# A change to a kernel

A Trainium2 kernel in Tile for eight cores. Each change is traced through the code before it is run; then its result is given, and at the end why.

## The inputs

From the reference program:

~~~python
kernel_name = 'mk_seq_preln_d1_jaxref_r2_464dff'
~~~

The reference program's inputs, by name, type and shape, before any split over the cores:

~~~text
L0_attn_x: bfloat16 [8, 1024, 512]
L0_attn_Wd_q_w: bfloat16 [512, 256]
L0_attn_Wd_q_b: bfloat16 [256]
L0_attn_Wu_q_w: bfloat16 [256, 512]
L0_attn_Wu_q_b: bfloat16 [512]
L0_attn_Wq_r_w: bfloat16 [256, 512]
L0_attn_Wq_r_b: bfloat16 [512]
L0_attn_Wk_r_w: bfloat16 [512, 512]
L0_attn_Wk_r_b: bfloat16 [512]
L0_attn_Wd_kv_w: bfloat16 [512, 256]
L0_attn_Wd_kv_b: bfloat16 [256]
L0_attn_Wu_k_w: bfloat16 [256, 512]
L0_attn_Wu_k_b: bfloat16 [512]
L0_attn_Wu_v_w: bfloat16 [256, 512]
L0_attn_Wu_v_b: bfloat16 [512]
L0_attn_Wo_w: bfloat16 [512, 512]
L0_attn_Wo_b: bfloat16 [512]
L0_ffn_W_r: bfloat16 [512, 512]
L0_ffn_W_k: bfloat16 [512, 512]
L0_ffn_W_v: bfloat16 [512, 512]
L0_ffn_mu_r: bfloat16 [512]
L0_ffn_mu_k: bfloat16 [512]
~~~

## The kernel

This version passes the check below.

~~~python
import numpy as np
from concourse import mybir
BF = mybir.dt.bfloat16
F16 = mybir.dt.float16
F32 = mybir.dt.float32
I32 = mybir.dt.int32
AF = mybir.ActivationFunctionType
OP = mybir.AluOpType
AX = mybir.AxisListType
S, D, H, DH = 1024, 512, 16, 32
NT = S // 128
SCALE = float(1.0 / np.sqrt(528.0))
EPS = 1e-5
ALPHA = 3.6
SQRT_MAGIC = 0x1FBD1DF5
CHUNKS = [(0, 256), (256, 256), (512, 256), (768, 128), (896, 128)]
GROUPS = [1, 2, 3, 0]
PERIOD = 4
def input_shard_spec():
    return {"L0_attn_x": (("core_a", "core_b", "hbm"), None, None)}
def _tables():
    pos = np.arange(S, dtype=np.float32)[:, None]
    ids = np.arange(D // 2, dtype=np.float32)
    theta = (np.float32(10000.0) ** (-2.0 * ids) / (D // 2)).astype(np.float32)
    r = pos * theta[None, :]
    cos, sin = np.cos(r).astype(np.float32), np.sin(r).astype(np.float32)
    tab = np.zeros((128, S), np.float32)
    for i in range(16):
        tab[2 * i] = cos[:, i] - 1.0
        tab[2 * i + 1] = cos[:, i] - 1.0
        tab[32 + 2 * i] = -sin[:, i]
        tab[32 + 2 * i + 1] = sin[:, i]
    tab[64:] = tab[:64]
    fold = np.zeros((128, 2, 128), np.float32)
    for i in range(32):
        for k in range(2):
            fold[64 * k + i, k, i] = 1.0
            fold[64 * k + 32 + i, k, i] = 1.0
    ind = np.zeros((128, 128), np.float32)
    for p in range(128):
        b = (p // 32) ^ 1
        ind[p, 32 * b:32 * b + 32] = ALPHA * ALPHA
    return tab, fold, ind, np.eye(128, dtype=np.float32)
def kernel(tc, ins, outs):
    nc = tc.nc
    out = outs[0]
    I = lambda n: ins["L0_attn_" + n]
    npdt = lambda d: mybir.dt.np(d)
    tab, fold, ind, eye = _tables()
    tab_d = nc.inline_tensor(tab, name="rope_tab")
    fold_d = nc.inline_tensor(fold.astype(npdt(F16)), name="fold_tab")
    eyeh_d = nc.inline_tensor(eye.astype(npdt(F16)), name="eye_h")
    eyeb_d = nc.inline_tensor(eye.astype(npdt(BF)), name="eye_b")
    ind_d = nc.inline_tensor(ind, name="ind_tab")
    with (
        tc.sbuf_pool(name="const", bufs=1) as cp,
        tc.sbuf_pool(name="act", bufs=1) as ap,
        tc.sbuf_pool(name="work", bufs=2) as wp,
        tc.sbuf_pool(name="pexp", bufs=7) as pexp,
        tc.psum_pool(name="pss", bufs=2) as pss,
        tc.psum_pool(name="psa", bufs=2) as psa,
        tc.psum_pool(name="psx", bufs=2) as psx,
    ):
        x_sb = ap.tile([128, NT, D], BF, name="x_sb")
        xv = I("x")[0].rearrange("(t p) d -> p t d", p=128)
        def xload(t, n):
            nc.sync.dma_start(out=x_sb[:, t:t + n, :], in_=xv[:, t:t + n, :])
        def cload(shape, dt, src, name, eng=None):
            t = cp.tile(shape, dt, name=name)
            (eng or nc.sync).dma_start(out=t[:], in_=src)
            return t
        def wload(name, kt, n, eng=None):
            return cload([128, kt, n], BF, I(name).rearrange("(k p) n -> p k n", p=128), "w_" + name, eng)
        def bload(ap_, n, name, eng=None):
            return cload([128, n], BF, ap_.rearrange("(k p) -> p k", p=128), "b_" + name, eng)
        def tload(src, kt, name, eng):
            w = cp.tile([128, kt, 512], BF, name=name)
            for k in range(kt):
                eng.dma_start_transpose(w[:, k, :], src[:, k * 128:(k + 1) * 128])
            return w
        xload(0, 2)
        wdkvT = tload(I("Wd_kv_w"), 2, "wdkvT", nc.scalar)
        eyeh = cload([128, 128], F16, eyeh_d[:, :], "eyeh")
        wukv = cp.tile([128, 4, 512], BF, name="wukv")
        wuk, wuv = wukv[:, 0:2, :], wukv[:, 2:4, :]
        nc.scalar.dma_start(out=wuk, in_=I("Wu_k_w").rearrange("(k p) n -> p k n", p=128))
        xload(2, 2)
        eyeb = cload([128, 128], BF, eyeb_d[:, :], "eyeb")
        wkr = cp.tile([128, 4, 512], BF, name="wkr")
        nc.scalar.dma_start(out=wkr[:], in_=I("Wk_r_w").rearrange("(k p) n -> p k n", p=128))
        xload(4, 2)
        wdq = wload("Wd_q_w", 4, 256, nc.scalar)
        b_dq = bload(I("Wd_q_b"), 2, "dq", nc.scalar)
        xload(6, 2)
        wuqr = cp.tile([128, 4, 512], BF, name="wuqr")
        wuq, wqr = wuqr[:, 0:2, :], wuqr[:, 2:4, :]
        nc.sync.dma_start(out=wuq, in_=I("Wu_q_w").rearrange("(k p) n -> p k n", p=128))
        nc.sync.dma_start(out=wqr, in_=I("Wq_r_w").rearrange("(k p) n -> p k n", p=128))
        indt = cload([128, 128], F32, ind_d[:, :], "indt")
        b_uq = bload(I("Wu_q_b"), 4, "uq")
        b_qr = bload(I("Wq_r_b"), 4, "qr")
        wdkv = wload("Wd_kv_w", 4, 256)
        nc.sync.dma_start(out=wuv, in_=I("Wu_v_w").rearrange("(k p) n -> p k n", p=128))
        b_dkv = bload(I("Wd_kv_b"), 2, "dkv")
        b_uv = bload(I("Wu_v_b"), 4, "uv")
        b_o = cload([1, 512], BF, I("Wo_b")[None, :], "b_o")
        wo = wload("Wo_w", 4, 512)
        tabt = cload([128, S], F32, tab_d[:, :], "tabt")
        foldt = cload([128, 2, 128], F16, fold_d[:, :, :], "foldt")
        rbt = {}
        for nm in ("Wq_r_b", "Wk_r_b"):
            rbt[nm] = cload([1, 32], BF, I(nm)[0:32][None, :], "rbt" + nm)
        mu_r = bload(ins["L0_ffn_mu_r"], 4, "mur")
        mu_k = bload(ins["L0_ffn_mu_k"], 4, "muk")
        mhalf = cp.tile([128, 8], F32, name="mhalf")
        nc.gpsimd.memset(mhalf[:], -0.5)
        tiny = cp.tile([128, 8], F32, name="tiny")
        nc.gpsimd.memset(tiny[:], 0.0)
        nc.scalar.activation(tiny[:], tiny[:], AF.Exp)
        q_aug = ap.tile([128, 8, S], F16, name="q_aug")
        k_aug = ap.tile([128, 8, S], F16, name="k_aug")
        neg2 = float(np.array([-1.0, -1.0], np.float16).view(np.float32)[0])
        def aug_init(g, eng):
            for a in range(2):
                r0 = 64 * a + 32
                eng.memset(q_aug[r0:r0 + 32, 2 * g:2 * g + 2, :].bitcast(F32), 0.0)
                eng.memset(k_aug[r0:r0 + 32, 2 * g:2 * g + 2, :].bitcast(F32), neg2)
        onerow = cp.tile([1, 512], F16, name="onerow")
        v_aug = ap.tile([128, NT, H, 33], F16, name="v_aug")
        xnT = ap.tile([128, 4, S], F16, name="xnT", tag="ev0")
        xb = x_sb[:].bitcast(F16)
        xn2T = ap.tile([128, 4, 16 + S], F16, name="xn2T")
        rcall = ap.tile([128, 128], F32, name="rcall")
        wqS = cp.tile([128, 2, 512], F16, name="wqS")
        ctall = ap.tile([128, 4, S], F16, name="ctall", tag="ev1")
        ctq, ckv = ctall[:, 0:2, :], ctall[:, 2:4, :]
        wkE = cp.tile([128, 4, 512], F16, name="wkE")
        scn = [0]
        def scratch(shape=(128, 512), dt=F32):
            scn[0] += 1
            pool, tag = ((pss, "sc"), (psx, "px"), (psx, "px"), (pss, "sc"), (psx, "px"), (psa, "av"))[scn[0] % 5]
            return pool.tile(list(shape), dt, name="scr", tag=tag)
        GA = GROUPS[0]
        def fold(g, pre=False):
            p = (scratch() if pre else misc()).rearrange("p (c n) -> p c n", c=4)
            cs = slice(g * 128, g * 128 + 128)
            for c in range(4):
                for j in range(2):
                    nc.tensor.matmul(p[:, c, :], wdkvT[:, j, c * 128:(c + 1) * 128], wuk[:, j, cs], start=(j == 0), stop=False)
                nc.tensor.matmul(p[:, c, :], eyeb[:], wkr[:, c, cs], start=False, stop=True)
            if pre:
                nc.scalar.copy(wkE[:, :, cs], p[:])
            else:
                nc.vector.tensor_copy(wkE[:, :, cs], p[:])
        mv = ap.tile([128, NT, 2], F32, name="mv")
        ve1 = ap.tile([128, NT], F32, name="ve1")
        rs1 = ap.tile([128, NT], F32, name="rs1")
        def ln_stats(t, n):
            for u in range(t, t + n):
                st = wp.tile([128, 6], F32, name="st")
                nc.vector.bn_stats(st[:], x_sb[:, u, :])
                nc.vector.bn_aggr(mv[:, u, :], st[:])
            nc.vector.tensor_scalar_add(ve1[:, t:t + n], mv[:, t:t + n, 1], EPS)
            nc.gpsimd.tensor_tensor(rs1[:, t:t + n], ve1[:, t:t + n], mhalf[:, 0:n], op=OP.pow)
        xns = {}
        def ln_x(t):
            xn = wp.tile([128, D], F16, name="xn", bufs=4)
            nc.vector.tensor_scalar(xn[:], x_sb[:, t, :], mv[:, t, 0:1], rs1[:, t:t + 1], op0=OP.subtract, op1=OP.mult)
            xns[t] = xn
        def ln_t(t):
            xn = xns[t]
            pt = scratch((128, 4, 128), F16)
            for c in range(4):
                nc.tensor.transpose(pt[:, c, :], xn[:, c * 128:(c + 1) * 128], eyeh[:])
            nc.scalar.copy(xnT[:, :, t * 128:(t + 1) * 128], pt[:])
        bqv = cp.tile([128, 4], F32, name="bqv")
        bdt = cp.tile([128, 4], F32, name="bdt")
        bdf = {"q": bdt[:, 0:2], "kv": bdt[:, 2:4]}
        def bias_prep():
            for cs in (slice(GA * 128, GA * 128 + 128), slice(0, GA * 128), slice(GA * 128 + 128, 512)):
                if cs.stop > cs.start:
                    nc.gpsimd.tensor_tensor(wqS[:, :, cs], wuq[:, :, cs], wqr[:, :, cs], op=OP.add)
        kst_t, qst_t, ind_t, mean_t, rope_t = {}, {}, {}, {}, {}
        tailst = {"on": False, "n": 0}
        def misc(dt=F32):
            if tailst["on"]:
                tailst["n"] += 1
                if tailst["n"] % 2:
                    return pss.tile([128, 512], dt, name="pxs", tag="sc")
            return psx.tile([128, 512], dt, name="px", tag="px")
        def evac(o, p):
            if tailst["on"]:
                nc.scalar.copy(o, p)
            else:
                nc.vector.tensor_copy(o, p)
        def ct_unit(kind, m, half, new=misc, pre=False):
            w, dst, b = (wdq, ctq, b_dq) if kind == "q" else (wdkv, ckv, b_dkv)
            cols = slice(half * 512, (half + 1) * 512)
            p = new()
            for c in range(4):
                nc.tensor.matmul(p[:], w[:, c, m * 128:(m + 1) * 128], xnT[:, c, cols], start=(c == 0), stop=(c == 3))
            if pre and m == 0:
                nc.scalar.activation(dst[:, m, cols], p[:], AF.Identity, bias=bdf[kind][:, m:m + 1])
            else:
                nc.vector.tensor_scalar_add(dst[:, m, cols], p[:], bdf[kind][:, m:m + 1])
        def slots(dst, g, half):
            cols = slice(half * 512, (half + 1) * 512)
            return [dst[64 * (j % 2):64 * (j % 2) + 32, 2 * g + j // 2, cols] for j in range(4)]
        def k_unit(g, half, new=misc, pre=False):
            p = new()
            cols = slice(half * 512, (half + 1) * 512)
            extra = rope_t.get(half) if g == 0 else None
            for c in range(4):
                nc.tensor.matmul(p[:], wkE[:, c, g * 128:(g + 1) * 128], xnT[:, c, cols], start=(c == 0), stop=(c == 3 and extra is None))
            if extra is not None:
                nc.tensor.matmul(p[:], foldt[:, 1, :], extra[:], start=False, stop=True)
            if half == 0:
                st = wp.tile([128, 6], F32, name="kst")
                nc.vector.bn_stats(st[:], p[:])
                kmv = wp.tile([128, 3], F32, name="kmv", bufs=4)
                nc.vector.bn_aggr(kmv[:, 0:2], st[:])
                iv = wp.tile([128, 128], BF, name="iv", bufs=4)
                nc.vector.tensor_scalar(iv[:], indt[:], kmv[:, 1:2], None, op0=OP.mult)
                ind_t[g], mean_t[g] = iv, kmv
                nc.vector.tensor_scalar(kmv[:, 2:3], kmv[:, 0:1], -1.0, None, op0=OP.mult)
            kmv = mean_t[g]
            ks = wp.tile([128, 512], F16, name="ks")
            if pre:
                nc.scalar.activation(ks[:], p[:], AF.Identity, bias=kmv[:, 2:3])
            else:
                nc.vector.tensor_scalar(ks[:], p[:], kmv[:, 0:1], None, op0=OP.subtract)
            def put():
                for j, d in enumerate(slots(k_aug, g, half)):
                    if pre:
                        nc.vector.tensor_copy(d, ks[32 * j:32 * j + 32, :])
                    else:
                        nc.sync.dma_start(out=d, in_=ks[32 * j:32 * j + 32, :])
            if pre == "late":
                return put
            put()
        def q_unit(g, half, new=misc, pre=False):
            p = new()
            cols = slice(half * 512, (half + 1) * 512)
            extra = rope_t.get(half) if g == 0 else None
            for c in range(2):
                nc.tensor.matmul(p[:], wqS[:, c, g * 128:(g + 1) * 128], ctq[:, c, cols], start=(c == 0), stop=(c == 1 and extra is None))
            if extra is not None:
                nc.tensor.matmul(p[:], foldt[:, 0, :], extra[:], start=False, stop=True)
            sq = wp.tile([128, 512], BF, name="sq", bufs=2)
            qst_t[(g, half)] = sq
            qs = wp.tile([128, 512], F16, name="qs")
            if pre:
                nc.scalar.activation(qs[:], p[:], AF.Identity, bias=bqv[:, g:g + 1])
            else:
                nc.vector.tensor_scalar_add(qs[:], p[:], bqv[:, g:g + 1])
            nc.vector.tensor_tensor(sq[:], qs[:], qs[:], op=OP.mult)
            for j, d in enumerate(slots(q_aug, g, half)):
                if pre:
                    nc.vector.tensor_copy(d, qs[32 * j:32 * j + 32, :])
                else:
                    nc.sync.dma_start(out=d, in_=qs[32 * j:32 * j + 32, :])
        def m_unit(g, half, new=misc, pre=False, c0=0, c1=512):
            p = new()
            cs = slice(c0, c1)
            nc.tensor.matmul(p[:, cs], ind_t[g][:], qst_t[(g, half)][:, cs], start=True, stop=True)
            y = wp.tile([128, 512], I32, name="my", bufs=1)
            nc.vector.tensor_scalar(y[:, cs], p[:, cs].bitcast(I32), 1, None, op0=OP.logical_shift_right)
            nc.vector.tensor_scalar(y[:, cs], y[:, cs], float(SQRT_MAGIC), None, op0=OP.add)
            mr = wp.tile([128, 512], F16, name="mr", bufs=2)
            nc.vector.tensor_scalar(mr[:, cs], y[:, cs].bitcast(F32), 60000.0, None, op0=OP.min)
            cols = slice(half * 512 + c0, half * 512 + c1)
            for j in range(4):
                a, b = j % 2, 32 * (j ^ 1)
                d = q_aug[64 * a + 32:64 * a + 33, 2 * g + j // 2, cols]
                if not pre:
                    nc.sync.dma_start(out=d, in_=mr[b:b + 1, cs])
                elif j < 2 and c0 == 0:
                    nc.scalar.copy(d, mr[b:b + 1, cs])
                else:
                    nc.vector.tensor_copy(d, mr[b:b + 1, cs])
        def v_unit(g, half, new=misc):
            p = new()
            for i in range(4):
                t = 4 * half + i
                for c in range(2):
                    nc.tensor.matmul(p[:, i * 128:(i + 1) * 128], ckv[:, c, t * 128:(t + 1) * 128], wuv[:, c, g * 128:(g + 1) * 128],
                                     start=(c == 0), stop=(c == 1))
            nc.vector.tensor_copy(v_aug[:, 4 * half:4 * half + 4, 4 * g:4 * g + 4, 0:32], p.rearrange("p (i h d) -> p i h d", i=4, d=32))
        wrs, wT = {}, {}
        def rope_setup():
            wk0 = cp.tile([128, 4, 64], F16, name="wk0")
            wq0 = cp.tile([128, 2, 64], F16, name="wq0")
            br = cp.tile([1, 128], F16, name="br_all")
            def spread(dst, src, o):
                nc.gpsimd.tensor_copy(dst[:, :, o:o + 32], src)
                sv = src.rearrange("p k (i e) -> p k i e", e=2)
                dv = dst[:, :, o + 32:o + 64].rearrange("p k (i e) -> p k i e", e=2)
                nc.gpsimd.tensor_copy(dv[:, :, :, 0:1], sv[:, :, :, 1:2])
                nc.gpsimd.tensor_copy(dv[:, :, :, 1:2], sv[:, :, :, 0:1])
            spread(wq0, wqr[:, :, 0:32], 0)
            spread(wk0, wkr[:, :, 0:32], 0)
            brv = br[:].rearrange("p (k n) -> p k n", k=1)
            spread(brv, rbt["Wq_r_b"][:].rearrange("p (k n) -> p k n", k=1), 0)
            spread(brv, rbt["Wk_r_b"][:].rearrange("p (k n) -> p k n", k=1), 64)
            wrs.update(k0=wk0, q0=wq0, b=br)
        def rope_unit(half):
            cols = slice(half * 512, (half + 1) * 512)
            p = misc()
            nc.tensor.matmul(p[:], wrs["b"][:], onerow[:], start=True, stop=False, skip_group_check=True)
            for c in range(2):
                nc.tensor.matmul(p[0:64, :], wrs["q0"][:, c, :], ctq[:, c, cols], start=False, stop=(c == 1), skip_group_check=True)
            for c in range(4):
                nc.tensor.matmul(p[64:128, :], wrs["k0"][:, c, :], xnT[:, c, cols], start=False, stop=(c == 3), skip_group_check=True)
            d = wp.tile([128, 512], F16, name="rd", bufs=2)
            nc.vector.tensor_tensor(d[:], p[:], tabt[:, cols], op=OP.mult)
            rope_t[half] = d
        def bias_unit2():
            bvb = wp.tile([128, 4, 128], F16, name="bvb", bufs=1)
            nc.vector.tensor_copy(bvb[:], b_uv[:].rearrange("p (m o) -> p m o", o=1).broadcast_to([128, 4, 128]))
            bo16 = wp.tile([1, 512], F16, name="bo16", bufs=1)
            nc.vector.tensor_copy(bo16[:], b_o[:])
            return bvb, bo16
        def bias_unit3(bvb, bo16):
            p = misc()
            for m in range(4):
                nc.tensor.matmul(p[:], bvb[:, m, :], wo[:, m, :], start=(m == 0), stop=False)
            nc.tensor.matmul(p[:], onerow[:, 0:128], bo16[:], start=False, stop=True)
            bb = wp.tile([128, 512], F32, name="bb", bufs=1)
            nc.vector.tensor_copy(bb[:], p[:])
            for t in range(NT):
                nc.gpsimd.tensor_tensor(xb[:, t, :], x_sb[:, t, :], bb[:], op=OP.add)
        pts, avp, o_t = {}, {}, {}
        def qk(key):
            ci, g, ti = key
            q0, qn = CHUNKS[ci]
            kpt = 512 // qn
            kb, pj = kpt * (ti // 2), ti % 2
            sc = pss.tile([128, 2, 512], F32, name="sc", tag="sc")
            for ki in range(kpt):
                kt = kb + ki
                for a in range(2):
                    r = slice(64 * a, 64 * a + 64)
                    nc.tensor.matmul(sc[:, a, ki * qn:(ki + 1) * qn], k_aug[r, 2 * g + pj, kt * 128:(kt + 1) * 128],
                                     q_aug[r, 2 * g + pj, q0:q0 + qn], start=True, stop=True)
            pe = pexp.tile([128, 2, 512], BF, name="pe")
            nc.scalar.activation(pe[:], sc[:], AF.Exp, scale=SCALE)
            pts[key] = pe
        def av(key):
            ci, g, ti = key
            q0, qn = CHUNKS[ci]
            kpt, nt = 512 // qn, qn // 128
            kb, pj = kpt * (ti // 2), ti % 2
            if ti == 0:
                avp[(ci, g)] = psa.tile([128, nt, 4, 33], F32, name="av", tag="av")
            acc = avp[(ci, g)]
            pe = pts.pop(key)
            for ki in range(kpt):
                kt = kb + ki
                for a in range(2):
                    j = 2 * pj + a
                    for u in range(nt):
                        first = kt == 0 and ti == 0 and a == 0 and u == 0 and ki == 0
                        nc.tensor.matmul(acc[:, u, j, :], pe[:, a, ki * qn + u * 128:ki * qn + (u + 1) * 128], v_aug[:, kt, 4 * g + j, :],
                                         start=first, stop=(kt == NT - 1), skip_group_check=True)
            if ti == 2 * (NT // kpt) - 1:
                if ci not in o_t:
                    o_t[ci] = wp.tile([128, nt, D], F16, name="o_t", bufs=3)
                base = (q0 // 128) * 16 + g * 4 * nt
                rc = rcall[:, base:base + 4 * nt].rearrange("p (u j) -> p u j", u=nt)
                nc.vector.reciprocal(rc, acc[:, :, :, 32])
                nc.vector.tensor_tensor(o_t[ci][:, :, g * 128:(g + 1) * 128].rearrange("p u (j d) -> p u j d", d=32), acc[:, :, :, 0:32],
                                        rc.rearrange("p u (j o) -> p u j o", o=1).broadcast_to([128, nt, 4, 32]), op=OP.mult)
                return (ci, g)
            return None
        def post(ci, tail=False):
            q0, qn = CHUNKS[ci]
            nt = qn // 128
            t0 = q0 // 128
            stt = {}
            ot = o_t[ci]
            units = []
            def oT_unit(u):
                pt = misc(F16).rearrange("p (c q) -> p c q", c=4)
                for c in range(4):
                    nc.tensor.transpose(pt[:, c, :], ot[:, u, c * 128:(c + 1) * 128], eyeh[:])
                o = wp.tile([128, 4, 128], F16, name="oT", bufs=3)
                evac(o[:], pt)
                stt[("oT", u)] = o
            def wo_unit(u):
                p = misc()
                o = stt[("oT", u)]
                for c in range(4):
                    nc.tensor.matmul(p[:], o[:, c, :], wo[:, c, :], start=(c == 0), stop=(c == 3))
                x1 = wp.tile([128, D], F32, name="x1", bufs=4)
                nc.vector.tensor_tensor(x1[:], p[:], xb[:, t0 + u, :], op=OP.add)
                stt[("x1", u)] = x1
                st = wp.tile([128, 6], F32, name="st")
                nc.vector.bn_stats(st[:], x1[:])
                mv2 = wp.tile([128, 2], F32, name="mv2")
                nc.vector.bn_aggr(mv2[:], st[:])
                ve = wp.tile([128, 1], F32, name="ve2")
                nc.vector.tensor_scalar_add(ve[:], mv2[:, 1:2], EPS)
                rs = wp.tile([128, 1], F32, name="rs2")
                nc.gpsimd.tensor_tensor(rs[:], ve[:], mhalf[:, 0:1], op=OP.pow)
                stt[("ln", u)] = (mv2, rs)
            def xn_unit(u):
                mv2, rs = stt[("ln", u)]
                x1 = stt[("x1", u)]
                xn = wp.tile([128, D], F16, name="xn", bufs=4)
                nc.vector.tensor_scalar(xn[:], x1[:], mv2[:, 0:1], rs[:], op0=OP.subtract, op1=OP.mult)
                stt[("xn", u)] = xn
            def xT_unit(u):
                pt = misc(F16).rearrange("p (c q) -> p c q", c=4)
                xn = stt[("xn", u)]
                for c in range(4):
                    nc.tensor.transpose(pt[:, c, :], xn[:, c * 128:(c + 1) * 128], eyeh[:])
                evac(xn2T[:, :, 16 + (t0 + u) * 128:16 + (t0 + u + 1) * 128], pt)
                if u == nt - 1:
                    mix()
            def mix():
                xc = xn2T[:, :, 16 + q0:16 + q0 + qn]
                xp = xn2T[:, :, 15 + q0:15 + q0 + qn]
                dd = wp.tile([128, 4, qn], F16, name="dd", tag="dd", bufs=1)
                nc.vector.tensor_tensor(dd[:], xc, xp, op=OP.subtract)
                xk = wp.tile([128, 4, qn], F16, name="xk", tag="xk", bufs=1)
                for c in range(4):
                    nc.vector.scalar_tensor_tensor(xk[:, c, :], dd[:, c, :], mu_k[:, c:c + 1], xn2T[:, c, 15 + q0:15 + q0 + qn], op0=OP.mult, op1=OP.add)
                xr = wp.tile([128, 4, qn], F16, name="xr", tag="xr", bufs=1)
                for c in range(4):
                    nc.vector.scalar_tensor_tensor(xr[:, c, :], dd[:, c, :], mu_r[:, c:c + 1], xn2T[:, c, 15 + q0:15 + q0 + qn], op0=OP.mult, op1=OP.add)
                stt["xk"], stt["xr"] = xk, xr
                stt["ka"] = wp.tile([128, 4, qn], BF, name="ka", tag="ka", bufs=1)
            mper = 512 // qn
            def k_u(i):
                p = misc()
                for mi in range(mper):
                    m = i * mper + mi
                    for c in range(4):
                        nc.tensor.matmul(p[:, mi * qn:(mi + 1) * qn], wT["W_k"][:, c, m * 128:(m + 1) * 128], stt["xk"][:, c, :],
                                         start=(c == 0), stop=(c == 3))
                kr = wp.tile([128, 512], BF, name="kr")
                if tailst["on"]:
                    nc.scalar.activation(kr[:], p[:], AF.Relu)
                else:
                    nc.vector.tensor_scalar_max(kr[:], p[:], 0.0)
                eng = nc.vector if tailst["on"] else nc.gpsimd
                eng.tensor_tensor(stt["ka"][:, i * mper:(i + 1) * mper, :].rearrange("p m q -> p (m q)"), kr[:], kr[:], op=OP.mult)
            def r_u(u):
                p = misc()
                for c in range(4):
                    nc.tensor.matmul(p[:], stt["xr"][:, c, u * 128:(u + 1) * 128], wT["W_r"][:, c, :], start=(c == 0), stop=(c == 3))
                th = wp.tile([128, 512], BF, name="th", bufs=3)
                nc.scalar.activation(th[:], p[:], AF.Tanh, scale=0.5)
                stt[("th", u)] = th
            def v_u(u):
                p = misc()
                for c in range(4):
                    nc.tensor.matmul(p[:], stt["ka"][:, c, u * 128:(u + 1) * 128], wT["W_v"][:, c, :], start=(c == 0), stop=(c == 3))
                w_ = wp.tile([128, 512], F32, name="w_", bufs=1)
                nc.vector.scalar_tensor_tensor(w_[:], stt[("th", u)][:], 1.0, p[:], op0=OP.add, op1=OP.mult)
                mine = wp.tile([128, D], BF, name="mine", bufs=4)
                nc.vector.scalar_tensor_tensor(mine[:], w_[:], 0.5, stt[("x1", u)][:], op0=OP.mult, op1=OP.add)
                send(u, mine)
            def send(u, mine):
                every = ap.tile([128, 8, D], BF, name="every", tag="ev%d" % ((sent[0] + 2) % 3))
                sent[0] += 1
                dst = every[:]
                with tc.collective(replica_groups=[list(range(8))], shared_outs=[dst], sems=1) as cc:
                    (recv,) = cc.sems
                    inc = cc.remote_dma_broadcast_einops(dst, mine[:], remote_sem=recv, repeat="R p f -> S p R f")
                    cc.wait_inc(recv, inc, acquire=[dst])
                nc.sync.dma_start(out=out.rearrange("r (t p) d -> p r t d", p=128)[:, :, t0 + u, :], in_=every[:])
            for u in range(nt):
                units.append((2 if u == 0 else 0, lambda u=u: oT_unit(u)))
            for u in range(nt):
                units.append((1 if u == 0 else 0, lambda u=u: wo_unit(u)))
            for u in range(nt):
                units.append((2 if u == 0 else 0, lambda u=u: xn_unit(u), 0))
            for u in range(nt):
                units.append((1 if u == 0 else 0, lambda u=u: xT_unit(u)))
            for i in range(4 // mper):
                units.append((2 if i == 0 else 0, lambda i=i: k_u(i)))
            for u in range(nt):
                units.append((0, lambda u=u: r_u(u)))
            for u in range(nt):
                units.append((1 if u == 0 else 0, lambda u=u: v_u(u)))
            return units
        def first_group():
            g = GROUPS[0]
            aug_init(g, nc.gpsimd)
            nc.gpsimd.memset(v_aug[:, :, :, 32:33], 1.0)
            ln_stats(0, 2)
            ln_stats(2, 2)
            fold(g, True)
            ln_x(0)
            ln_x(1)
            ln_t(0)
            ln_t(1)
            ln_stats(4, 2)
            ln_x(2)
            ln_x(3)
            ln_t(2)
            ln_t(3)
            ln_stats(6, 2)
            for t in range(4, 8):
                ln_x(t)
            nc.vector.tensor_copy(bdf["q"], b_dq[:])
            nc.vector.tensor_add(bqv[:], b_uq[:], b_qr[:])
            bias_prep()
            put_k = k_unit(g, 0, scratch, "late")
            ct_unit("q", 0, 0, scratch, True)
            ct_unit("q", 1, 0, scratch, True)
            ln_t(4)
            ln_t(5)
            put_k()
            nc.vector.tensor_copy(bdf["kv"], b_dkv[:])
            q_unit(g, 0, scratch, True)
            ln_t(6)
            ln_t(7)
            m_unit(g, 0, scratch, True, 0, 256)
            ct_unit("kv", 0, 0, scratch, True)
            ct_unit("kv", 1, 0, scratch, True)
            nc.gpsimd.memset(onerow[:], 1.0)
            nc.gpsimd.memset(xn2T[:, :, 0:16], 0.0)
            for gg in GROUPS[1:]:
                aug_init(gg, nc.gpsimd)
            rope_setup()
        def ffn_load():
            for nm in ("W_k", "W_r", "W_v"):
                w = cp.tile([128, 4, 512], BF, name="wT_" + nm)
                for k in range(4):
                    nc.sync.dma_start_transpose(w[:, k, :], ins["L0_ffn_" + nm][:, k * 128:(k + 1) * 128])
                wT[nm] = w
        order = []
        for g in GROUPS:
            order += [(0, g), (1, g)]
        for ci in range(2, len(CHUNKS)):
            order += [(ci, g) for g in GROUPS]
        keys = []
        for ci, g in order:
            kpt = 512 // CHUNKS[ci][1]
            keys += [(ci, g, ti) for ti in range(2 * (NT // kpt))]
        queues, slot, sent = [], [0], [0]
        def chain(units):
            queues.append({"u": list(units), "ready": slot[0]})
        held = {}
        need = {}
        high, low = [], []
        def mark(key, q):
            need[key] = (q, len(q))
        high += [(0, lambda: v_unit(GA, 0))]
        mark(("av", 0, GA, 0), high)
        high += [(0, lambda: k_unit(GA, 1, misc, True))]
        mark((0, GA, 4), high)
        high += [(0, lambda: m_unit(GA, 0, misc, True, 256, 512))]
        mark((1, GA, 0), high)
        high += [(0, lambda m=m: ct_unit("kv", m, 1)) for m in range(2)]
        high += [(0, lambda: v_unit(GA, 1))]
        mark(("av", 0, GA, 4), high)
        for g in GROUPS[1:]:
            if g == 0:
                high += [(0, lambda m=m: ct_unit("q", m, 1)) for m in range(2)]
                high += [(0, lambda: rope_unit(0)), (0, lambda: rope_unit(1))]
            high += [(0, lambda g=g: fold(g)), (0, lambda g=g: q_unit(g, 0)), (0, lambda g=g: k_unit(g, 0)),
                     (0, lambda g=g: k_unit(g, 1)), (0, lambda g=g: m_unit(g, 0))]
            mark((0, g, 0), high)
            high += [(0, lambda g=g: v_unit(g, 0)), (0, lambda g=g: v_unit(g, 1))]
            mark(("av", 0, g, 0), high)
            if g == GROUPS[1]:
                high += [(0, lambda: held.update(b=bias_unit2()) or bias_unit3(*held["b"]))]
        ffn_load()
        for i, g in enumerate(GROUPS):
            low += [(0, lambda g=g: q_unit(g, 1))]
            if i > 0:
                low += [(1, lambda g=GROUPS[i - 1]: m_unit(g, 1))]
                mark((2, GROUPS[i - 1], 0), low)
        low += [(1, lambda: m_unit(GROUPS[-1], 1))]
        mark((2, GROUPS[-1], 0), low)
        total = {id(high): len(high), id(low): len(low)}
        def force(key):
            if key in need:
                q, n = need[key]
                u = queues[0 if q is high else 1]["u"]
                while total[id(q)] - len(u) < n:
                    u.pop(0)[1]()
        chain(high)
        chain(low)
        def run_filler():
            s = slot[0]
            for qd in queues:
                while qd["u"] and len(qd["u"][0]) == 3 and s >= qd["ready"] + qd["u"][0][0]:
                    qd["u"].pop(0)[1]()
                    qd["ready"] = s
                if qd["u"] and len(qd["u"][0]) == 2 and s >= qd["ready"] + qd["u"][0][0]:
                    qd["u"].pop(0)[1]()
                    qd["ready"] = s + 1
                    return True
            return False
        E = mybir.EngineType
        with tc.manual_schedule(engines={E.PE, E.Activation, E.DVE, E.Pool}):
            first_group()
            done = set()
            def av_batch(ks):
                for k in ks:
                    force(("av",) + k)
                    fin = av(k)
                    if fin:
                        done.add(fin)
                        ci = fin[0]
                        if all((ci, g) in done for g in GROUPS):
                            chain(post(ci))
            prev, pos, credit = [], 0, 0.0
            while pos < len(keys):
                cur = keys[pos:pos + 2]
                credit = min(credit + (2.0 if pos < 16 else 1.6), 2.0)
                pos += 2
                for k in cur:
                    force(k)
                    qk(k)
                slot[0] += 1
                if credit >= 1.0 and run_filler():
                    credit -= 1.0
                av_batch(prev)
                slot[0] += 1
                if credit >= 1.0 and run_filler():
                    credit -= 1.0
                prev = cur
            av_batch(prev)
            tailst["on"] = True
            while any(qd["u"] for qd in queues):
                slot[0] += 1
                run_filler()
~~~

## The check

Each version is built for the chip and then run in the instruction-level simulator with its race detector on. The run must end, and the outputs must be finite and agree with the reference within bounds. A version can fail by a data race, a semaphore race, a deadlock, NaN or inf, wrong values, a read of memory that it has not written, or a refusal by the build. The simulator fills memory that was never written with NaN and refuses most reads of bytes that still belong to an earlier tile. Tile gives a tile its slot at its first write; tiles of one tag take their slots in the order in which the code first writes them, while other ready work may be reordered; a deadlock over slots is found when the kernel is built.

## Change 1, to the kernel above

~~~diff
--- before.py
+++ after.py
@@ -15,7 +15,8 @@
 SQRT_MAGIC = 0x1FBD1DF5
 CHUNKS = [(0, 256), (256, 256), (512, 256), (768, 128), (896, 128)]
 GROUPS = [1, 2, 3, 0]
-PERIOD = 4
+FL = 16
+RC_MAX, RC_MIN = 1e30, 1e-33
 def input_shard_spec():
     return {"L0_attn_x": (("core_a", "core_b", "hbm"), None, None)}
 def _tables():
@@ -112,6 +113,8 @@
             rbt[nm] = cload([1, 32], BF, I(nm)[0:32][None, :], "rbt" + nm)
         mu_r = bload(ins["L0_ffn_mu_r"], 4, "mur")
         mu_k = bload(ins["L0_ffn_mu_k"], 4, "muk")
+        onecol = cp.tile([128, 1], BF, name="onecol")
+        nc.gpsimd.memset(onecol[:], 1.0)
         mhalf = cp.tile([128, 8], F32, name="mhalf")
         nc.gpsimd.memset(mhalf[:], -0.5)
         tiny = cp.tile([128, 8], F32, name="tiny")
@@ -372,6 +375,65 @@
                                         rc.rearrange("p u (j o) -> p u j o", o=1).broadcast_to([128, nt, 4, 32]), op=OP.mult)
                 return (ci, g)
             return None
+        def range_flag():
+            hi = wp.tile([128, 1], F32, name="hi", bufs=1)
+            nc.vector.reduce_max(hi[:], rcall[:], axis=AX.X)
+            lo = wp.tile([128, 1], F32, name="lo", bufs=1)
+            nc.vector.tensor_reduce(lo[:], rcall[:], axis=AX.X, op=OP.min)
+            ok = wp.tile([128, 1], F32, name="ok", bufs=1)
+            nc.vector.tensor_scalar(ok[:], hi[:], RC_MAX, None, op0=OP.is_le)
+            ok2 = wp.tile([128, 1], F32, name="ok2", bufs=1)
+            nc.vector.tensor_scalar(ok2[:], lo[:], RC_MIN, None, op0=OP.is_ge)
+            both = wp.tile([128, 1], F32, name="both", bufs=1)
+            nc.vector.tensor_tensor(both[:], ok[:], ok2[:], op=OP.mult)
+            fl = wp.tile([128, FL], BF, name="fl", bufs=1)
+            nc.vector.tensor_scalar(fl[:], both[:].broadcast_to([128, FL]), -1.0, 1.0, op0=OP.mult, op1=OP.add)
+            held["flag"] = fl
+        def read_flag():
+            ev = held["every"]
+            f = wp.tile([128, 1], F32, name="fred", bufs=1)
+            nc.vector.reduce_max(f[:], ev[:, :, D], axis=AX.X)
+            fb = wp.tile([128, 1], BF, name="fredb", bufs=1)
+            nc.vector.tensor_copy(fb[:], f[:])
+            p = misc()
+            nc.tensor.matmul(p[0:1, 0:1], fb[:], onecol[:], start=True, stop=True)
+            fi = wp.tile([1, 1], I32, name="fi", bufs=1)
+            nc.vector.tensor_copy(fi[:], p[0:1, 0:1])
+            return nc.values_load(fi[0:1, 0:1], min_val=0, max_val=128)
+        def true_max():
+            mx = wp.tile([128, NT, H], F32, name="mx", bufs=1)
+            for h in range(H):
+                g, j = h // 4, h % 4
+                r = slice(64 * (j % 2), 64 * (j % 2) + 32)
+                sl = 2 * g + j // 2
+                for t in range(NT):
+                    sc = pss.tile([128, 2, 512], F32, name="scm", tag="sc")
+                    for half in range(2):
+                        nc.tensor.matmul(sc[:, half, :], q_aug[r, sl, t * 128:(t + 1) * 128], k_aug[r, sl, half * 512:(half + 1) * 512],
+                                         start=True, stop=True)
+                    nc.vector.reduce_max(mx[:, t, h:h + 1], sc[:].rearrange("p a b -> p (a b)"), axis=AX.X)
+            mh = wp.tile([128, NT, H], F16, name="mh", bufs=1)
+            nc.vector.tensor_scalar(mh[:], mx[:], 60000.0, -60000.0, op0=OP.min, op1=OP.max)
+            mt = wp.tile([16, S], F16, name="mt", bufs=1)
+            for t in range(NT):
+                pt = misc(F16)
+                nc.tensor.transpose(pt[0:16, 0:128], mh[:, t, :], eyeh[:])
+                nc.vector.tensor_copy(mt[:, t * 128:(t + 1) * 128], pt[0:16, 0:128])
+            for h in range(H):
+                g, j = h // 4, h % 4
+                r0 = 64 * (j % 2) + 32
+                nc.sync.dma_start(out=q_aug[r0:r0 + 1, 2 * g + j // 2, :], in_=mt[h:h + 1, :])
+        def safe_path():
+            held["safe"] = True
+            o_t.clear()
+            true_max()
+            for ci in range(len(CHUNKS)):
+                for g in GROUPS:
+                    for k in [k for k in keys if k[:2] == (ci, g)]:
+                        qk(k)
+                        av(k)
+                for u in post(ci):
+                    u[1]()
         def post(ci, tail=False):
             q0, qn = CHUNKS[ci]
             nt = qn // 128
@@ -430,6 +492,8 @@
                     nc.vector.scalar_tensor_tensor(xr[:, c, :], dd[:, c, :], mu_r[:, c:c + 1], xn2T[:, c, 15 + q0:15 + q0 + qn], op0=OP.mult, op1=OP.add)
                 stt["xk"], stt["xr"] = xk, xr
                 stt["ka"] = wp.tile([128, 4, qn], BF, name="ka", tag="ka", bufs=1)
+                if flagged(nt - 1):
+                    range_flag()
             mper = 512 // qn
             def k_u(i):
                 p = misc()
@@ -458,18 +522,25 @@
                     nc.tensor.matmul(p[:], stt["ka"][:, c, u * 128:(u + 1) * 128], wT["W_v"][:, c, :], start=(c == 0), stop=(c == 3))
                 w_ = wp.tile([128, 512], F32, name="w_", bufs=1)
                 nc.vector.scalar_tensor_tensor(w_[:], stt[("th", u)][:], 1.0, p[:], op0=OP.add, op1=OP.mult)
-                mine = wp.tile([128, D], BF, name="mine", bufs=4)
-                nc.vector.scalar_tensor_tensor(mine[:], w_[:], 0.5, stt[("x1", u)][:], op0=OP.mult, op1=OP.add)
+                mine = wp.tile([128, D + FL], BF, name="mine", bufs=3)
+                nc.vector.scalar_tensor_tensor(mine[:, 0:D], w_[:], 0.5, stt[("x1", u)][:], op0=OP.mult, op1=OP.add)
+                if flagged(u):
+                    nc.vector.tensor_copy(mine[:, D:D + FL], held["flag"][:])
                 send(u, mine)
+            def flagged(u):
+                return not held.get("safe") and ci == len(CHUNKS) - 1 and u == nt - 1
             def send(u, mine):
-                every = ap.tile([128, 8, D], BF, name="every", tag="ev%d" % ((sent[0] + 2) % 3))
+                n = D + FL if flagged(u) else D
+                every = ap.tile([128, 8, n], BF, name="every", tag="ev%d" % ((sent[0] + 2) % 3))
                 sent[0] += 1
                 dst = every[:]
+                if flagged(u):
+                    held["every"] = every
                 with tc.collective(replica_groups=[list(range(8))], shared_outs=[dst], sems=1) as cc:
                     (recv,) = cc.sems
-                    inc = cc.remote_dma_broadcast_einops(dst, mine[:], remote_sem=recv, repeat="R p f -> S p R f")
+                    inc = cc.remote_dma_broadcast_einops(dst, mine[:, 0:n], remote_sem=recv, repeat="R p f -> S p R f")
                     cc.wait_inc(recv, inc, acquire=[dst])
-                nc.sync.dma_start(out=out.rearrange("r (t p) d -> p r t d", p=128)[:, :, t0 + u, :], in_=every[:])
+                nc.sync.dma_start(out=out.rearrange("r (t p) d -> p r t d", p=128)[:, :, t0 + u, :], in_=every[:, :, 0:D])
             for u in range(nt):
                 units.append((2 if u == 0 else 0, lambda u=u: oT_unit(u)))
             for u in range(nt):
@@ -630,3 +701,6 @@
             while any(qd["u"] for qd in queues):
                 slot[0] += 1
                 run_filler()
+        flag = read_flag()
+        with tc.If(flag != 0):
+            safe_path()
~~~

### Trace

Step 1. The hunks, in order.
- `PERIOD` goes; `FL = 16`, `RC_MAX`, `RC_MIN` arrive.
- `onecol` [128,1] BF is added to `cp`, memset by Pool.
- `range_flag`, `read_flag`, `true_max` and `safe_path` are new. They touch `rcall`, `q_aug`, `k_aug`, the tags "sc" and "px", and about a dozen `wp` tiles.
- `mix` calls `range_flag` when `flagged(nt - 1)`.
- `mine` becomes [128,528] with bufs 3 instead of 4. `every` becomes [128,8,528] for one send. The collective source is `mine[:, 0:n]` and the output DMA reads `every[:, :, 0:D]`.
- After the manual schedule: `flag = read_flag()`, then `tc.If(flag != 0)` around `safe_path()`.

Step 2. Names. `PERIOD` has no other use in the printed kernel. `held`, `keys`, `sent` and `wT` are bound before `first_group()` and the main loop run, so the closures find them. `flagged` is defined in `post` below `mix`, but `mix` runs only when a unit runs, after `post` has returned. `AX` and `OP` are imported.

Step 3. When is `range_flag` traced, and is all of `rcall` written by then? `flagged(nt-1)` needs `ci == 4`, and chunk 4 has nt = 1, so it fires once, in `xT_unit(0)`. Columns come from `base = (q0 // 128) * 16 + g * 4 * nt`.
- Chunk 0 (nt 2): bases 0, 8, 16, 24, covering 0..31.
- Chunk 2: q0 = 512, base 64, covering 64..95.
- Chunk 3 (nt 1): 96..111. Chunk 4: 112..127.

With chunk 1 at 32..63, all 128 columns are covered. `post(4)` is chained only after `all((ci, g) in done ...)` for chunk 4, and `order` puts every other chunk earlier. The reciprocals therefore precede both reductions in DVE trace order, and Tile adds the waits.

Step 4. The flag arithmetic. `hi` and `lo` are [128,1] F32; `is_le` and `is_ge` give 1 or 0; `both` is their product; `fl = both * -1 + 1` over a broadcast [128,16]. For ordinary denominators 1/sum lies far inside 1e-33..1e30, so `fl` is 0. All operands are SBUF starting at partition 0, so the Trainium skill's VectorE warning on differing quadrants is not met. Each bufs=1 tile is written once, and its reader follows.

Step 5. Does a send read unwritten columns of `mine`? For sends 0..6, `n = D`, the source is `mine[:, 0:512]`, and columns 512..527 are neither written nor read. For send 7 (`ci` 4, u 0), `n = 528` and `nc.vector.tensor_copy(mine[:, D:D + FL], held["flag"][:])` fills the rest before `send`. `held["flag"]` was set in `mix`, which precedes `v_u` in the unit list. The destination is [128,8,528], so f = 528 on both sides. The output DMA takes 512 of it, matching the DRAM shape.

Step 6. Could `mine` with three slots close a cycle? Write i waits for send i-3. Tags run sent 0 → ev2, 1 → ev0, 2 → ev1, 3 → ev2, ..., 7 → ev0.
- Write 3 waits for send 0, which goes to ev2, a tag no earlier tile held.
- Write 4 (post 2) waits for send 1, whose ev0 needs `xnT` released. The last reader, `k_unit(0, 1)`, is forced before `(0, 0, 0)`, long before.
- Write 5 waits for send 2, whose ev1 needs `ctall` released. Its last reader `q_unit(0, 1)` is in `low`, forced by the mark on `(2, GROUPS[-1], 0)`, before `post(2)` is chained.
- Write 7 waits for send 4, whose ev0 needs the output DMA of send 1.

Every wait points back in trace order on all eight cores.

Step 7. Space, in bytes per partition.
- `cp`: the large tiles total 49792, small ones under 600.
- `ap`: 82944 before. ev0 now is 8448, so 83200.
- `pexp`: 7 × 2048 = 14336.
- `wp`: 58368 before, plus small statistics of about 500. `mine` goes from 4096 to 3168. New: `mx` 512, `mh` 256, `mt` 2048, `fl` 32, and nine scalars at 32 each or less, 288. Sum: 58368 - 928 + 3136 = 60576, plus 500.

Total: at most 49792 + 600 + 83200 + 14336 + 60576 + 500 = 209004. The Trainium skill's SBUF page gives about 208 KiB usable, which is 212992. Almost 4 KB remains. PSUM gains no tag: sc 2×2 banks, av 2, px 2 make 8.

Step 8. `read_flag`. `ev[:, :, D]` is [128,8], written by the eight ranks' broadcasts. Does anything order it after arrival? `cc.wait_inc(recv, inc, acquire=[dst])` acquires the whole `every`, and the read is on that tile. The slot is ev0; its next tenant would be sent 9 + 1 = 10, traced inside the If, so it is still held. `fb` [128,1] is stationary and `onecol` moving, giving out [1,1] in PSUM, and DVE reads exactly `p[0:1, 0:1]`. The matmul starts with `start=True`. `fi` is I32 in SBUF, and the sum lies in 0..128, the declared bounds. `onecol` was memset before. All ranks read the same eight flags, so all take the same branch, and no core can enter the collectives alone.

Step 9. `safe_path` must still build. `true_max`: operands start at partition 0 or 64 with 32 rows, and each output half is 512 fp32, one bank. `scm` is two banks under tag "sc", fully written before `reduce_max`. `mh[:, t, :]` is [128,16] F16, transposed with `eyeh` into F16 `pt[0:16, 0:128]`. The DMA writes row 64*(j%2)+32 of slot 2g + j//2, the row `m_unit` writes, against the -1 row of `k_aug`.

Step 10. Slots in `safe_path`. Each `qk(k)` is followed by `av(k)`, so at most one `pe` is held. `o_t.clear()` makes `av` create new output tiles, with one live per chunk. Per chunk nt ≤ 2, so `x1` (4), `th` (3), `oT` (3) and `mine` (3) suffice. `held["safe"]` makes `flagged` false, so n = 512 and `range_flag` is not repeated. `xn2T` is rewritten chunk by chunk, with column 15 still zero.

Step 11. Can `tc.collective` stand inside `tc.If`, and does `flag != 0` produce a condition the If accepts? The lines that decide this lie in the builder; the Trainium skill does not say. Nothing printed contradicts either use.

Step 12. Weighing. No printed line yields a race, a stale read or an illegal operand. On the checked inputs the flag should be zero, leaving outputs as before. The riskiest new access is DVE's `ev[:, :, D]`, closed by `cc.wait_inc(recv, inc, acquire=[dst])` with all 528 columns written in `mine`. The residual risk is the build of collectives under the If. The forecast is a pass.

Verdict before the run: it passes the check (chance of passing: 72 in 100).

### Result

The version passed the check.

## Why change 1 passed

A near version deadlocked:

~~~text
concourse.bass_interp.DeadlockException: Deadlock detected!
Tile o_t_2748 (needed by I-2750, InstTensorTensor from kernel.py::374) is waiting for a slot of tag 'o_t' (without tag= or offset=, a tile's tag is its name) of pool 'work' (bufs=3); all of that tag's slots are held by o_t_2105, o_t_652, o_t_881.
If the tiles on a line above must be live at the same time, raise bufs= for their tag or give some of them another tag.
Core 0, ins I-2757, InstTensorTensor from kernel.py::456 deadlocked waiting for instruction I-2750, InstTensorTensor from kernel.py::374 to start in instruction I-2757
[cut]
~~~

From that version to this one:

~~~diff
--- before.py
+++ after.py
@@ -426,4 +426,5 @@
         def safe_path():
             held["safe"] = True
+            o_t.clear()
             true_max()
             for ci in range(len(CHUNKS)):
~~~

The place where the near version broke is the `o_t` tag, with three slots. The main schedule writes five such tiles, one per chunk, so chunk 3 needs an early tile released. Tile releases a tile only after all its accessors, as the builder's rules state, and accesses traced in the If arm count.

`safe_path` calls `av` again for every chunk, and `av` makes a tile only under `if ci not in o_t`. With `o_t.clear()`, the arm gets fresh tiles. The main path's last access to each old tile is its own `oT_unit`, so slots free in order.

Without that line, the arm writes and reads the main path's tiles again. The first three therefore stay held until code traced after the main path. The message shows this: `o_t_2748` waits while `o_t_2105`, `o_t_652` and `o_t_881` hold all three slots. The waiting instruction is an InstTensorTensor, as is the `av` write of `o_t[ci]`. The tiles are likely those of chunks 0 to 2, with chunk 3 waiting, since the arm allocates none there. Tile found this while building, so nothing reached a chip.

The flag is likely 0 on the checked inputs; the arm's numerical result is then not run.

The trace in hindsight. The forecast was right. Step 10 decided it: "`o_t.clear()` makes `av` create new output tiles". It did not trace what the old tiles would do to the main path's slots, which the near version's message shows.

Step 7 is false in "nine scalars at 32 each or less, 288": there are eight (`hi`, `lo`, `ok`, `ok2`, `both`, `fred`, `fredb`, `fi`), at most 256. The new tiles come to 3104, `wp` to 60544 and the total to at most 208972, still under about 208 KiB.

Step 6 names the wrong mark for `q_unit(0, 1)`. That unit is appended to `low` before `mark((2, GROUPS[i - 1], 0), low)` runs for the last `i`, so the mark on `(2, GROUPS[2], 0)`, one group earlier, already forces it. The step's conclusion stands, since it is still traced before `post(2)` is chained.

Step 11 rested on builder lines not shown. The pass settles that a collective under `tc.If` and `flag != 0` build.

To carry over. When an added conditional arm reuses helpers that cache tiles in a dictionary, check whether it touches the earlier path's tiles again. Such accesses delay their release, and a tag with fewer slots than the earlier path's tiles can then deadlock at build.
